# A change to a kernel

A Trainium2 kernel in raw Bass. Each change is traced through the code before it is run; then its result is given, and at the end why.

## The inputs

The reference program's inputs, by name, type and shape:

~~~text
x: float32 [16, 128, 256]
ctx_512: float32 [16, 128, 128]
itok_BxS2xS_0_7: int32 [16, 128, 128]
L0_attn_Wq: float32 [256, 256]
L0_attn_bq: float32 [256]
L0_attn_Wk: float32 [256, 256]
L0_attn_bk: float32 [256]
L0_attn_Wv: float32 [256, 256]
L0_attn_bv: float32 [256]
L0_attn_Wo: float32 [256, 256]
L0_attn_bo: float32 [256]
L0_xattn_proj_in: float32 [8, 512, 256]
L0_xattn_proj_out: float32 [8, 256, 512]
L0_ffn_weight: float32 [256, 256]
~~~

## The kernel

This version passes the check below. Parts that the changes do not touch are left out, as marked.

~~~python
from contextlib import ExitStack
import concourse.bass as bass
from concourse import mybir
ALU = mybir.AluOpType
ACT = mybir.ActivationFunctionType
AX_X = mybir.AxisListType.X
F32 = mybir.dt.float32
BF16 = mybir.dt.bfloat16
F16 = mybir.dt.float16
I32 = mybir.dt.int32
P = 128
BATCH, SEQ, D = 16, 128, 256
HEADS = 16
DH = D // HEADS
TOPK = 32
EXPERTS, HIDDEN = 8, 512
CD = D // P
CH = HIDDEN // P
UB = 2
UT = UB * SEQ
UNITS = BATCH // UB
HG = P // DH
GROUPS = HEADS // HG
TILES = UB * GROUPS
QB = P // HG
BLOCKS = SEQ // QB
FREE_BLOCKS = TOPK // QB
HALF = BLOCKS // 2
STRIP = 32
STRIPS = [slice(i, i + STRIP) for i in range(0, P, STRIP)]
SH = STRIP // DH
VW = DH + 1
SCALE = DH ** -0.5
EPS = 1e-5
MASKED = -1e30
TAKEN = -3e38
ROUND = 1.5 * 2.0 ** 23
QPOS, QNEG = 7, 8
RING_STEPS = 2 * EXPERTS
STAGED = 2
RING = 6
EXPONENT = 1 << 23
def keys(j):
    return QB * (j + 1)
def pitch(half):
    return QB * (HALF * (half + 1) - 1)
def score_at(j):
    half, i = divmod(j, HALF)
    return (HI_FROM if half else 0) + pitch(half) * i
def prob_at(j):
    return 64 * j if j < HALF else 64 * HALF + P * (j - HALF)
P_COLS = prob_at(BLOCKS)
SEL_FROM = prob_at(FREE_BLOCKS)
HI_FROM = pitch(0) * (HALF - 1) + keys(HALF - 1)
S_COLS = HI_FROM + pitch(1) * (HALF - 1) + keys(BLOCKS - 1)
LO_FROM = 512 - HI_FROM
ROUNDS = TOPK // 8
STAGES = 2 * ROUNDS - 1
SEL_GROUP = (BLOCKS - FREE_BLOCKS) // 2
SEL_STEPS = 2 * STAGES
def expert_steps():
    steps = [("L1", 0, 0), ("L1", 0, 1)]
    for e in range(1, EXPERTS):
        steps += [("L1", e, 0), ("L2", e - 1, 0), ("L1", e, 1), ("L2", e - 1, 1)]
    return steps + [("L2", EXPERTS - 1, 0), ("L2", EXPERTS - 1, 1)]
SLOTS = 4 * EXPERTS
STEADY = {
# ... lines 68 to 70 left out
    "spread_q": -11.5, "k": 24, "copy_k": -14.5, "v": 10, "copy_v": 34.5, "load_x": 16, "load_ctx": 33.25,
    "x_plus_bo": 15.75, "gate_sums": 30, "turn_o": 37, "copy_ot": 36.5, "out_proj": 38.75, "ln1_stats": 39.5,
    "rstd1": 38.75, "ln1_apply": 42, "turn_x1": 41.75, "x1t_high": 42, "x1t_low": 43, "gate_scale": 46.5,
    "experts": 44, "relu": 0, "h_low": 0, "gate_out": 0.5, "gated_add": 0.5, "ln2_stats": 77, "rstd2": 77.5,
    "ln2_apply": 79.75, "turn_x2": 80.5, "x2t_high": 78, "x2t_low": 80.75, "hadamard": 81, "quantise": 82.5,
    "to_q4": 84.25, "turn_q4": 86.75, "copy_q4t": 86.5, "ffn": 88.75, "ffn_scale": 88.5, "ffn_residual": 90,
    "ln3_stats": 98.5, "rstd3": 97.25, "ln3_apply": 100.5, "store": 112.5,
}
FIRST = STEADY | {
    "shift0": 2.5, "shift1": 1.25, "shift2": 0.5, "shift3": -0.25, "scores": -3, "copy_scores": -1.75, "select": 3,
    "copy_probs": 9, "k": -5.75, "x_plus_bo": 24.5, "gate_sums": 31.5, "experts": 42.5, "relu": 0.5, "gate_out": 1.5,
    "h_low": -3.5, "rstd1": 37.75, "copy_v": 5.75, "v": -4.25, "pace": 0.875, "rstd3": 98, "gated_add": 1,
    "turn_o": 36.5, "exp": 6.25, "copy_q4t": 84.5, "copy_k": -5.25, "x2t_high": 78.25, "normalise": 12.5,
    "quantise": 83.5, "load_xt": 3.5, "store": 124, "gate_scale": 48.75, "x1t_low": 42.5, "x2t_low": 82,
    "turn_q4": 86, "ln2_apply": 81.75, "ln2_stats": 76, "load_x": 20.25, "rstd2": 77, "copy_probs2": 9.75,
    "hadamard": 80.75, "copy_ot": 35.25, "spread_q": -14.5, "q": -16.5, "ffn_residual": 89.75, "copy_q": -9.75,
    "load_ctx": 29.25, "ln3_stats": 97, "ffn": 88, "ln1_apply": 41.75,
}
SECOND = STEADY | {
    "shift2": -1, "copy_scores": -4.75, "select": 4.5, "pace": 0.5, "copy_probs": 8.75, "ln1_apply": 42.5,
    "h_low": -0.5, "ffn": 90.25, "ffn_scale": 90, "spread_q": -14, "copy_q4t": 87.5, "ln1_stats": 41, "keep": 6.75,
    "x1t_high": 40.75, "shift3": -2, "turn_probs": 8.25, "turn_x1": 42, "x2t_low": 79.75, "out_proj": 38.5,
    "rstd3": 98.5, "ln3_stats": 99.75, "turn_o": 37.25, "load_ctx": 46.5, "ln2_stats": 75.75, "copy_ot": 37.5,
    "turn_q4": 87.75, "normalise": 13.5, "ln3_apply": 107.25, "copy_q": -10.5, "copy_probs2": 10.25, "load_x": 19,
    "gate_scale": 46.25, "rstd1": 36.75, "copy_v": 41.75, "gate_sums": 31.75, "quantise": 82, "load_xt": -10.5,
    "gated_add": -1, "copy_k": -20.25, "to_q4": 84.75, "k": 19, "turn_probs2": 9,
}
LAST = STEADY | {
    "shift2": 0, "normalise": 11.75, "x_plus_bo": 20.25, "gate_sums": 31.5, "experts": 43.75, "copy_probs": 8.75,
    "turn_probs2": 9, "shift1": 0.25, "copy_k": -11, "ffn": 94.75, "out_proj": 38.5, "attend": 13.5, "to_q4": 87.25,
    "rstd2": 76.75, "copy_scores": -6, "ffn_residual": 78.5, "exp": 5, "ffn_scale": 88, "turn_o": 37.25,
    "turn_x2": 77.5, "copy_q4t": 89.25, "ln3_stats": 99.25, "copy_v": 32, "rstd1": 39.25, "store": 116.25,
    "ln1_apply": 41, "ln2_apply": 76.75, "quantise": 85.25, "ln2_stats": 71.5, "v": 11.75, "load_xt": -11.75,
    "gate_scale": 49.75, "x2t_high": 82.5, "spread_q": -13.5, "rstd3": 98.75, "keep": 7.75, "copy_q": -12.25,
    "ln1_stats": 37.5, "hadamard": 81.5, "k": 25, "x2t_low": 81.25, "gate_out": -0.5,
}
PREP_SLOTS = 6.0
PREP = {
    "load_w": 14.5, "w_squares": 0.75, "w_sum": 1.5, "w_scale": 2.75, "w_high": 3.75, "w1_low": 1, "w2_low": 5.25,
    "ffn_abs": -8.25, "ffn_sum": 1, "ffn_ternary": 43.5,
}
AHEAD = {
    "load_xa": 6.25, "k": -0.25, "copy_k": -0.25, "v": 0.75, "copy_v": 1.25, "at1": 10, "at2": 13.75, "at3": 17.5,
    "at4": 24.5, "at5": 43.5, "at6": 55, "at7": 117.75,
}
TILE_STEPS = (("pe", "scores"), ("act", "copy_scores"), ("act", "exp"), ("dve", "keep"), ("pe", "attend"),
              ("dve", "normalise"))
UNIT_STEPS = (
    ("sp", "load_xt"), ("pe", "q"), ("act", "copy_q"), ("pe", "k"), ("act", "copy_k"), ("pe", "v"), ("act", "copy_v"),
    ("sp", "load_ctx"), ("sp", "load_x"), ("pool", "x_plus_bo"), ("pe", "turn_o"), ("act", "copy_ot"),
    ("pe", "out_proj"), ("dve", "ln1_stats"), ("pool", "rstd1"), ("dve", "ln1_apply"), ("pe", "turn_x1"),
    ("act", "x1t_high"), ("dve", "x1t_low"), ("dve", "gate_scale"),
    ("dve", "ln2_stats"), ("pool", "rstd2"), ("dve", "ln2_apply"), ("pe", "turn_x2"), ("act", "x2t_high"),
    ("dve", "x2t_low"), ("pe", "hadamard"), ("dve", "quantise"), ("act", "to_q4"), ("pe", "turn_q4"),
    ("act", "copy_q4t"), ("pe", "ffn"), ("dve", "ffn_scale"), ("pool", "ffn_residual"), ("dve", "ln3_stats"),
    ("pool", "rstd3"), ("act", "ln3_apply"), ("sp", "store"),
)
AHEAD_STEPS = (("sp", "load_xa"), ("pe", "k"), ("act", "copy_k"), ("pe", "v"), ("act", "copy_v"))
PREP_STEPS = (("sp", "load_w"), ("act", "w_squares"), ("pe", "w_sum"), ("dve", "w_scale"), ("act", "w_high"),
              ("pool", "w1_low"), ("pool", "w2_low"))
def build_schedule():
    placed = []
    def put(slot, engine, name, v, *args):
        placed.append((slot, (engine, name, v, args)))
    for v in range(UNITS):
        at = FIRST if v == 0 else SECOND if v == 1 else LAST if v == UNITS - 1 else STEADY
        base = SLOTS * v
        for i, (kind, e, z) in enumerate(expert_steps()):
            s = base + at["experts"] + i
            put(s, "pe", kind, v, e, z)
            if kind == "L1":
                put(s + at["relu"], "act", "relu", v, e, z)
                put(s + at["h_low"], "pool", "h_low", v, e, z)
            elif z == 1:
                put(s + at["gate_out"], "act", "gate_out", v, e)
                put(s + at["gated_add"], "pool", "gated_add", v, e)
        for k in range(TILES):
            tile = base + SLOTS // TILES * k + at[f"shift{k}"]
            put(tile, "dve", "first_max", v, k)
            for r in range(STAGES):
                put(tile + at["select"] + r // 2 * at["pace"], "dve", "select", v, k, r)
            for engine, name in TILE_STEPS:
                put(tile + at[name], engine, name, v, k)
            for half, n in enumerate(("", "2")):
                put(tile + at["turn_probs" + n], "pe", "turn_probs", v, k, half)
                put(tile + at["copy_probs" + n], "act", "copy_probs", v, k, half)
            put(base + at["spread_q"] + k, "pool", "spread_q", v, k)
        for b in range(UB):
            put(base + at["gate_sums"] + b, "dve", "gate_sums", v, b)
        for engine, name in UNIT_STEPS:
            if v == 0 or (engine, name) not in AHEAD_STEPS:
                put(base + at[name], engine, name, v)
        if v > 0:
            for engine, name in AHEAD_STEPS:
                put(AHEAD[f"at{v}"] + AHEAD[name], engine, name, v)
    for e in range(EXPERTS):
        for engine, name in PREP_STEPS:
            first = PREP_SLOTS * e
            if name == "load_w":
                first = max(0, first - PREP_SLOTS * STAGED + max(PREP["w1_low"], PREP["w2_low"]) - PREP["w_squares"])
            put(first + PREP[name], engine, name, 0, e)
    for engine, name in (("act", "ffn_abs"), ("pe", "ffn_sum"), ("dve", "ffn_ternary")):
        put(PREP[name], engine, name, 0)
    return [step for _, step in sorted(placed, key=lambda x: x[0])]
SCHEDULE = build_schedule()
def decoder_layer(nc, x, xt, ctx_w, itok, wqt, bq, wkt, bk, wvt, bv, wot, bo, w1t, w2t, ffnt,
                  c_ident, c_hadamard, c_causal, c_heads, out):
    with ExitStack() as stack:
        def sb(name, shape, dt=F32):
            return stack.enter_context(nc.sbuf_tensor(name, shape, dt))
        def sem(name):
            return stack.enter_context(nc.semaphore(name))
        def bank(name):
            return stack.enter_context(nc.psum_tensor(name, [P, 512], F32))
        wq_sb, wk_sb, wv_sb, wo_sb = (sb(n, [P, CD, D]) for n in ("wq_sb", "wk_sb", "wv_sb", "wo_sb"))
        bq_sb, bk_sb, bv_sb = (sb(n, [P, CD]) for n in ("bq_sb", "bk_sb", "bv_sb"))
        bo_sb = sb("bo_sb", [P, D])
        w1_hi, w1_lo = (sb(n, [P, EXPERTS, CD, HIDDEN], F16) for n in ("w1_hi", "w1_lo"))
        w2_hi, w2_lo = (sb(n, [P, EXPERTS, CH, D], F16) for n in ("w2_hi", "w2_lo"))
        w1_raw = sb("w1_raw", [P, STAGED, CD, HIDDEN])
        w2_raw = sb("w2_raw", [P, STAGED, CH, D])
        w_sq = sb("w_sq", [P, EXPERTS, 2])
        w_ms = sb("w_ms", [P, EXPERTS, 2])
        w_half = sb("w_half", [P, EXPERTS, 2], I32)
        w_pow = sb("w_pow", [P, EXPERTS, 2])
        w_inv = sb("w_inv", [P, EXPERTS, 2])
        w_undo = sb("w_undo", [P, EXPERTS])
        had_h = sb("had_h", [P, CD, D], F16)
        tern_sb = sb("tern_sb", [P, CD, D], BF16)
# ... lines 200 to 223 left out
        xb_sb = sb("xb_sb", [P, UB, D])
        t1 = sb("t1", [P, UB, D])
        t3 = sb("t3", [P, UB, D])
        stats = sb("stats", [P, 3, UB, 6])
        meanvar = sb("meanvar", [P, 3, UB, 2])
        var_eps = sb("var_eps", [P, 3, UB])
        rstd = sb("rstd", [P, 3, UB])
        minus_mean = sb("minus_mean", [P, 3, UB])
        x1 = sb("x1", [P, UB, D])
        x1t_hi, x1t_lo = sb("x1t_hi", [P, CD, UT], F16), sb("x1t_lo", [P, CD, UT], F16)
        x2 = sb("x2", [P, UB, D])
        x2t_hi, x2t_lo = sb("x2t_hi", [P, CD, UT], F16), sb("x2t_lo", [P, CD, UT], F16)
        out_sb = sb("out_sb", [P, UB, D])
        had_sb, ffn_sb = out_sb, x2
        ctx_sb = sb("ctx_sb", [P, UB, SEQ])
        itok_sb = sb("itok_sb", [P, UB, SEQ], I32)
        gate_part = sb("gate_part", [P, UB, EXPERTS, SEQ], BF16)
        gate_raw = sb("gate_raw", [P, UB, EXPERTS])
        gate = sb("gate", [P, UB, EXPERTS])
        h_raw = sb("h_raw", [P, 2, 2, UT])
        h_hi, h_lo = sb("h_hi", [P, 2, CH, UT], F16), sb("h_lo", [P, 2, CH, UT], F16)
# ... lines 245 to 255 left out
        ps_s = stack.enter_context(nc.psum_tensor("ps_s", [P, 1024], F32))
# ... lines 257 to 263 left out
        w_squared, w_summed, w_step, w_high_ready, w1_low_step, w2_low_step, w2_low_ready, w_undo_step, had_cast = (
            sem(n) for n in ("w_squared", "w_summed", "w_step", "w_high_ready", "w1_low_step", "w2_low_step",
                             "w2_low_ready",
                             "w_undo_step", "had_cast"))
        s_xt, s_xa, s_x, s_ctx, s_store = sem("xt_loaded"), sem("xa_loaded"), sem("x_loaded"), sem("ctx_loaded"), sem("out_stored")
        zeroed, pool_const, cast_done, ffn_prep, ffn_abs, ffn_sum = (
            sem("zeroed"), sem("pool_const"), sem("cast_done"), sem("ffn_prep"), sem("ffn_abs"), sem("ffn_sum"))
        q_ready, k_ready, v_ready, s_ready, pt_ready, pv_ready = (
            sem(n) for n in ("q_ready", "k_ready", "v_ready", "s_ready", "pt_ready", "pv_ready"))
        ot_ready, y_ready, x1t_ready, l1_done, l2_done = (
            sem(n) for n in ("ot_ready", "y_ready", "x1t_ready", "l1_done", "l2_done"))
        x2t_ready, xh_ready, q4t_ready, f_ready = (
            sem(n) for n in ("x2t_ready", "xh_ready", "q4t_ready", "f_ready"))
# ... lines 277 to 281 left out
        max_ready, nmax_ready, sel_step, p_ready, rsum_ready, o_ready = (
            sem(n) for n in ("max_ready", "nmax_ready", "sel_step", "p_ready", "rsum_ready", "o_ready"))
        t1_ready, t3_ready, gate_summed, gate_ready, go_done, acc_done = (
            sem(n) for n in ("t1_ready", "t3_ready", "gate_summed", "gate_ready", "go_done", "acc_done"))
        x1_ready, x2_ready, out_ready = sem("x1_ready"), sem("x2_ready"), sem("out_ready")
        stat_step = [sem(f"stat_step{i}") for i in range(3)]
        dve_held, pool_held, act_held, pe_held = (
# ... lines 289 to 291 left out
        spread_ready, xb_ready, h_low_done = sem("spread_ready"), sem("xb_ready"), sem("h_low_done")
        eps_added = [sem(f"eps_added{i}") for i in range(3)]
        rstd_ready = [sem(f"rstd_ready{i}") for i in range(3)]
        centred = [sem(f"centred{i}") for i in range(3)]
        MISC = {
            "q": (q_copied, 1, lambda k: 1), "k": (k_copied, 1, lambda k: 1), "v": (v_copied, 1, lambda k: 1),
            "attend": (o_ready, TILES, lambda k: k + 1), "turn_o": (ot_copied, 1, lambda k: 1),
            "out_proj": (t1_ready, 1, lambda k: 1), "turn_x1": (x1t_low, 1, lambda k: 1),
            "turn_x2": (x2t_low, 1, lambda k: 1),
            "hadamard": (quant_step, 4, lambda k: 3), "turn_q4": (q4t_copied, 1, lambda k: 1),
            "ffn": (f_scaled, 1, lambda k: 1),
        }
        def walk(engine, step, eng):
            for e, name, v, args in SCHEDULE:
                if e == engine:
                    step(name, v, *args)
        def wait(eng, s, value):
            if value > 0:
                eng.wait_ge(s, value)
        block = stack.enter_context(nc.Block())
        @block.sync
        def _(sp):
            def rows(a):
                return a.rearrange("(c p) n -> p c n", p=P)
            def load_xt(v):
                wait(sp, q_ready, v)
                if v == 1:
                    sp.wait_ge(k_ready, 1)
                    sp.wait_ge(v_ready, 1)
                sp.dma_start(xt_sb[:, :, :], rows(xt)[:, :, v * UT:(v + 1) * UT]).then_inc(s_xt, 16)
            def step(name, v, *args):
# ... lines 323 to 325 left out
                elif name == "load_xa":
                    wait(sp, k_ready, v if v > 1 else 0)
                    wait(sp, v_ready, v if v > 1 else 0)
                    sp.dma_start(xa_sb[:, :, :], rows(xt)[:, :, v * UT:(v + 1) * UT]).then_inc(s_xa, 16)
                elif name == "load_x":
# ... lines 331 to 345 left out
                elif name == "store":
                    sp.wait_ge(out_ready, v + 1)
                    sp.dma_start(out.rearrange("b s d -> s b d")[:, v * UB:(v + 1) * UB, :], out_sb[:, :, :])\
                        .then_inc(s_store, 16)
            sp.dma_start(wq_sb[:, :, :], rows(wqt)).then_inc(s_qk, 16)
            load_xt(0)
# ... lines 352 to 359 left out
            sp.dma_start(bo_sb[:, :], bo.rearrange("(a n) -> a n", a=1).broadcast_to([P, D])).then_inc(s_vo, 16)
            sp.sem_inc(s_store, 16)
            walk("sp", step, sp)
            sp.wait_ge(s_store, 16 * (UNITS + 1))
        CONSTS = 5 * 16
        @block.gpsimd
        def _(pool):
# ... lines 367 to 369 left out
            nc.gpsimd.memset(pt_sb[:, :, :, :, :], 0.0).then_inc(pool_const, 1)
            pool.wait_ge(s_const, CONSTS)
            def step(name, v, *args):
                if name == "spread_q":
                    k, = args
                    b, g = divmod(k, GROUPS)
                    pool.wait_ge(q_copied, v + 1)
                    wait(pool, s_ready, TILES * (v - 1) + k + 1)
                    q_in = qt_sb[:, g, b * SEQ:(b + 1) * SEQ].rearrange("p (j a q) -> p j a q", a=1, q=QB)
                    nc.gpsimd.tensor_tensor(
# ... lines 380 to 382 left out
                elif name == "x_plus_bo":
                    pool.wait_ge(s_x, 16 * (v + 1))
                    if v == 0:
                        pool.wait_ge(s_vo, 64)
                    wait(pool, t1_ready, v)
                    for b in range(UB):
                        last = nc.gpsimd.tensor_tensor(xb_sb[:, b, :], x_sb[:, b, :], bo_sb[:, :], ALU.add)
                    last.then_inc(xb_ready, 1)
                elif name == "h_low":
                    e, z = args
                    i = RING_STEPS * v + 2 * e + z
                    pool.wait_ge(relu_done, 2 * i + 2)
                    wait(pool, l2_done, RING_STEPS * v + 2 * e - 2)
                    nc.gpsimd.tensor_tensor(h_lo[:, e % 2, 2 * z:2 * z + 2, :], h_raw[:, z, :, :],
                                            h_hi[:, e % 2, 2 * z:2 * z + 2, :], ALU.subtract)\
                        .then_inc(h_low_done, 1)
                elif name in ("w1_low", "w2_low"):
                    e, = args
                    i, raw, hi, lo, step_done, ready = (
                        (0, w1_raw, w1_hi, w1_lo, w1_low_step, w1_low_ready) if name == "w1_low" else
                        (1, w2_raw, w2_hi, w2_lo, w2_low_step, w2_low_ready))
                    pool.wait_ge(w_high_ready, 2 * e + i + 1)
                    nc.gpsimd.tensor_scalar(raw[:, e % STAGED, :, :], raw[:, e % STAGED, :, :],
                                            w_pow[:, e, i:i + 1], 1.0, ALU.mult, ALU.mult).then_inc(step_done, 1)
                    pool.wait_ge(step_done, e + 1)
                    nc.gpsimd.tensor_tensor(lo[:, e, :, :], raw[:, e % STAGED, :, :], hi[:, e, :, :],
                                            ALU.subtract).then_inc(ready, 1)
                elif name == "gated_add":
                    e, = args
                    pool.wait_ge(go_done, EXPERTS * v + e + 1)
                    prev = x1 if e == 0 else acc
                    wait(pool, acc_done, EXPERTS * v + e)
                    if e == 0:
                        wait(pool, x2_ready, v)
                    nc.gpsimd.tensor_tensor(acc[:, :, :], go_sb[:, e % 2, :, :], prev[:, :, :], ALU.add)\
                        .then_inc(acc_done, 1)
                elif name == "ffn_residual":
                    pool.wait_ge(f_scaled, v + 1)
                    wait(pool, out_ready, v)
                    nc.gpsimd.tensor_tensor(t3[:, :, :], f_sb[:, :, :], x2[:, :, :], ALU.add).then_inc(t3_ready, 1)
                elif name in ("rstd1", "rstd2", "rstd3"):
                    i = int(name[-1]) - 1
                    pool.wait_ge(stat_step[i], 2 * (v + 1))
                    pool.sem_inc(pool_held, 1)
                    nc.gpsimd.tensor_scalar(var_eps[:, i, :], meanvar[:, i, :, 1], EPS, None, ALU.add)\
                        .then_inc(eps_added[i], 1)
                    if i == 2:
                        nc.gpsimd.tensor_scalar(minus_mean[:, i, :], meanvar[:, i, :, 0], -1.0, None, ALU.mult)\
                            .then_inc(eps_added[i], 1)
                    pool.wait_ge(eps_added[i], (2 if i == 2 else 1) * (v + 1))
                    nc.gpsimd.tensor_tensor(rstd[:, i, :], var_eps[:, i, :], minus_half[:, :], ALU.pow)\
                        .then_inc(rstd_ready[i], 1)
            walk("pool", step, pool)
        @block.scalar
        def _(act):
            act.wait_ge(s_const, CONSTS)
            act.activation(ident_h[:, :], ident[:, :], ACT.Copy)
            act.activation(causal_h[:, :], causal[:, :], ACT.Copy).then_inc(cast_done, 1)
            def layernorm_apply(i, dst, src, v, ready):
                act.wait_ge(rstd_ready[i], v + 1)
                for b in range(UB):
                    last = act.activation(dst[:, b, :], src[:, b, :], ACT.Identity, bias=minus_mean[:, i, b:b + 1])
                last.then_inc(centred[i], 1)
                act.wait_ge(centred[i], v + 1)
                for b in range(UB):
                    last = act.activation(dst[:, b, :], dst[:, b, :], ACT.Copy, scale=rstd[:, i, b:b + 1])
                last.then_inc(ready, 1)
            def step(name, v, *args):
                n = TILES * v + args[0] if name in ("exp", "copy_scores", "copy_probs") else None
                if name == "copy_q":
                    act.wait_ge(q_ready, v + 1)
                    wait(act, spread_ready, TILES * v)
                    for g in range(GROUPS):
                        last = act.activation(qt_sb[:, g, :], ps_misc[:, g * UT:(g + 1) * UT], ACT.Identity,
                                              bias=bq_sb[:, g:g + 1])
                    last.then_inc(q_copied, 1)
                elif name == "copy_k":
                    act.wait_ge(k_ready, v + 1)
                    wait(act, s_ready, TILES * (v - RING + 1))
# ... lines 462 to 471 left out
                    k, = args
                    wait(act, p_ready, n - 1)
                    act.wait_ge(s_ready, n + 1)
                    act.activation(s_sb[:, k % 2, :], ps_s[:, LO_FROM:LO_FROM + S_COLS], ACT.Copy).then_inc(s_copied, 1)
                elif name == "exp":
                    k, = args
                    act.wait_ge(max_ready, n + 1)
                    act.sem_inc(act_held, 1)
                    act.activation(neg_max[:, k % 2, :], top8[:, k % 2, :, 0], ACT.Copy, scale=-SCALE)\
                        .then_inc(nmax_ready, 1)
                    act.wait_ge(nmax_ready, n + 1)
                    wait(act, pt_ready, 2 * n - 2)
                    if n < TILES * UNITS - 1:
                        act.wait_ge(s_copied, n + 2)
                    for j in range(BLOCKS):
                        m, at = QB * (j + 1), prob_at(j)
                        dst = p_sb[:, k % 2, at:at + m] if j < FREE_BLOCKS else ps_e[:, at - SEL_FROM:at - SEL_FROM + m]
                        last = act.activation(dst, s_sb[:, k % 2, score_at(j):score_at(j) + m], ACT.Exp,
                                              bias=neg_max[:, k % 2, j:j + 1], scale=SCALE)
                    last.then_inc(e_ready, 1)
                elif name == "copy_probs":
                    k, half = args
                    rows = P if half else P // 2
                    act.wait_ge(pt_ready, 2 * n + half + 1)
                    wait(act, pv_ready, n - 1)
                    act.activation(
                        pt_sb[0:rows, k % 2, :, HALF * half:HALF * (half + 1), :].rearrange("p h j q -> p j h q"),
                        ps_pt[0:rows, :].rearrange("p (j h q) -> p j h q", h=HG, q=QB), ACT.Copy)\
                        .then_inc(pt_copied, 1)
                elif name == "ln3_apply":
                    act.wait_ge(s_store, 16 * (v + 1))
                    layernorm_apply(2, out_sb, t3, v, out_ready)
                elif name == "copy_ot":
                    act.wait_ge(ot_ready, v + 1)
                    if v == 0:
                        act.wait_ge(s_vo, 64)
                    for c in range(CD):
                        last = act.activation(ot_sb[:, c, :], ps_misc[:, c * UT:(c + 1) * UT], ACT.Identity,
                                              bias=bv_sb[:, c:c + 1])
                    last.then_inc(ot_copied, 1)
                elif name in ("x1t_high", "x2t_high"):
                    ready, dst, done = ((x1t_ready, x1t_hi, x1t_high) if name == "x1t_high"
                                        else (x2t_ready, x2t_hi, x2t_high))
                    act.wait_ge(ready, v + 1)
                    act.activation(dst[:, :, :], ps_misc[:, :].rearrange("p (c t) -> p c t", c=CD), ACT.Copy)\
                        .then_inc(done, 1)
                elif name == "relu":
                    e, z = args
                    i = RING_STEPS * v + 2 * e + z
                    act.wait_ge(l1_done, i + 1)
                    wait(act, l2_done, RING_STEPS * v + 2 * e - 2)
                    act.activation(h_hi[:, e % 2, 2 * z:2 * z + 2, :],
                                   ps_z[z][:, :].rearrange("p (c t) -> p c t", c=2), ACT.Relu)\
                        .then_inc(relu_done, 1)
                    wait(act, h_low_done, i - 1)
                    act.activation(h_raw[:, z, :, :],
                                   ps_z[z][:, :].rearrange("p (c t) -> p c t", c=2), ACT.Relu)\
                        .then_inc(relu_done, 1)
                elif name == "gate_out":
                    e, = args
                    act.wait_ge(l2_done, RING_STEPS * v + 2 * e + 2)
                    if e == 0:
                        act.wait_ge(gate_ready, v + 1)
                    wait(act, acc_done, EXPERTS * v + e - 1)
                    for b in range(UB):
                        last = act.activation(go_sb[:, e % 2, b, :], ps_o[e % 2][:, b * D:(b + 1) * D], ACT.Copy,
# ... lines 538 to 566 left out
        def _(pe):
            misc_before = [None]
            def take_misc(name, v, k=0):
                if misc_before[0] is not None:
                    s, per_unit, count, v0, k0 = misc_before[0]
                    pe.wait_ge(s, v0 * per_unit + count(k0))
                misc_before[0] = (*MISC[name], v, k)
            def project(w, x_in, ready):
                for g in range(GROUPS):
                    for c in range(CD):
                        last = pe.matmul(ps_misc[:, g * UT:(g + 1) * UT], w[:, c, g * P:(g + 1) * P],
                                         x_in[:, c, :], start=c == 0, stop=c == CD - 1)
                last.then_inc(ready, 1)
            def wait_for_x(v):
                if v == 0:
                    pe.wait_ge(s_xt, 16)
                else:
                    pe.wait_ge(s_xa, 16 * v)
                return xt_sb if v == 0 else xa_sb
            def rows_by(lhs_parts, rhs, ready):
                terms = [(lhs, c) for c in range(CD) for lhs in lhs_parts]
                for b in range(UB):
                    for n, (lhs, c) in enumerate(terms):
                        last = pe.matmul(ps_misc[:, b * D:(b + 1) * D], lhs[:, c, b * SEQ:(b + 1) * SEQ],
                                         rhs[:, c, :], start=n == 0, stop=n == len(terms) - 1)
                last.then_inc(ready, 1)
            def turn(src, idn, ready, dst):
                for c in range(CD):
                    for b in range(UB):
                        last = pe.transpose(dst[:, c * UT + b * SEQ:c * UT + (b + 1) * SEQ],
                                            src[:, b, c * P:(c + 1) * P], idn[:, :])
                last.then_inc(ready, 1)
            def step(name, v, *args):
# ... lines 600 to 616 left out
                elif name == "scores":
# ... lines 618 to 628 left out
                    for i in range(HALF):
                        for half in range(2):
                            j = HALF * half + i
                            to = LO_FROM + score_at(j)
                            for s, at in enumerate(STRIPS):
                                pe.matmul(ps_s[STRIPS[s ^ half], to:to + keys(j)],
                                          q_spread[at, k, j, :, :].rearrange("p h q -> p (h q)"),
                                          kt_sb[at, v % RING, g, b * SEQ:b * SEQ + keys(j)], start=i == 0, stop=True,
                                          skip_group_check=True)
                    for half in range(2):
                        to, step_by = LO_FROM + score_at(HALF * half) + keys(HALF * half), pitch(half) + QB
                        for s, at in enumerate(STRIPS):
                            own = ps_s[STRIPS[s ^ half], to - step_by:to + (HALF - 1) * step_by]\
                                .rearrange("p (i c) -> p i c", i=HALF)
                            last = pe.matmul(own[:, :, step_by - QB:step_by], ident_h[at, at],
                                             causal_h[at, :].rearrange("p (i c) -> p i c", i=HALF),
                                             start=False, stop=True, skip_group_check=True)
                    last.then_inc(s_ready, 1)
                elif name == "turn_probs":
# ... lines 648 to 651 left out
                    for i in range(HALF):
                        at = prob_at(HALF * half + i)
                        last = pe.transpose(ps_pt[:, i * P:(i + 1) * P], p_sb[:, k % 2, at:at + P], ident[:, :])
                    last.then_inc(pt_ready, 1)
                elif name == "attend":
# ... lines 657 to 668 left out
                elif name == "turn_o":
                    pe.wait_ge(o_ready, TILES * (v + 1))
                    turn(o_sb, ident, ot_ready, ps_misc)
                elif name == "out_proj":
                    pe.wait_ge(ot_copied, v + 1)
                    rows_by([ot_sb], wo_sb, y_ready)
                elif name == "turn_x1":
                    pe.wait_ge(x1_ready, v + 1)
                    turn(x1, ident, x1t_ready, ps_misc)
                elif name == "L1":
                    e, z = args
                    i = RING_STEPS * v + 2 * e + z
                    if e == 0 and z == 0:
                        pe.wait_ge(x1t_low, v + 1)
                    if v == 0:
                        pe.wait_ge(w1_low_ready, e + 1)
                    wait(pe, relu_done, 2 * i - 2)
                    for d in range(2):
                        at = (2 * z + d) * P
                        terms = [(w, x, c) for c in range(CD) for w, x in ((w1_lo, x1t_hi), (w1_hi, x1t_lo),
                                                                           (w1_hi, x1t_hi))]
                        for n, (w, x, c) in enumerate(terms):
                            last = pe.matmul(ps_z[z][:, d * UT:(d + 1) * UT], w[:, e, c, at:at + P], x[:, c, :],
                                             start=n == 0, stop=n == len(terms) - 1)
                    last.then_inc(l1_done, 1)
                elif name == "L2":
# ... lines 695 to 698 left out
                    pe.wait_ge(h_low_done, RING_STEPS * v + 2 * e + 2)
                    wait(pe, go_done, EXPERTS * v + e - 1)
                    if v == 0 and e == 0:
                        pe.wait_ge(w_step, 3 * EXPERTS - 2)
                        pe.wait_ge(ffn_prep, 1)
                    terms = [(h, w, c) for c in range(CH) for h, w in ((h_lo, w2_hi), (h_hi, w2_lo), (h_hi, w2_hi))]
# ... lines 705 to 734 left out
        def _(dve):
            V = nc.vector
            def layernorm_stats(i, src, v):
                for b in range(UB):
                    last = V.bn_stats(stats[:, i, b, :], src[:, b, :])
                last.then_inc(stat_step[i], 1)
                dve.wait_ge(stat_step[i], 2 * v + 1)
                dve.sem_inc(dve_held, 1)
                for b in range(UB):
                    last = V.bn_aggr(meanvar[:, i, b, :], stats[:, i, b, :])
                last.then_inc(stat_step[i], 1)
            def layernorm_apply(i, dst, src, v, ready):
                dve.wait_ge(rstd_ready[i], v + 1)
                dve.sem_inc(dve_held, 1)
                for b in range(UB):
                    last = V.tensor_scalar(dst[:, b, :], src[:, b, :], meanvar[:, i, b, 0:1], rstd[:, i, b:b + 1],
                                           ALU.subtract, ALU.mult)
                last.then_inc(ready, 1)
            def step(name, v, *args):
# ... lines 754 to 763 left out
                elif name == "select":
# ... lines 765 to 769 left out
                    for i, j in enumerate(range(FREE_BLOCKS, BLOCKS)):
                        m = QB * (j + 1)
                        t = taken[:, prob_at(j):prob_at(j) + m]
                        if r > 0 and i % SEL_GROUP == 0:
                            dve.wait_ge(sel_step, SEL_STEPS * n + 2 * (r - 1) + i // SEL_GROUP + 1)
                        if i % SEL_GROUP == 0:
# ... lines 776 to 778 left out
                        elif r == 0:
                            last = V.match_replace(t, top8[:, k % 2, j, :],
                                                   s_sb[:, k % 2, score_at(j):score_at(j) + m], TAKEN)
                        else:
                            last = V.match_replace(t, next8[:, j, :], t, TAKEN)
                        if i % SEL_GROUP == SEL_GROUP - 1:
                            last.then_inc(sel_step, 1)
                elif name == "keep":
                    k, = args
                    n = TILES * v + k
                    dve.wait_ge(e_ready, n + 1)
                    dve.wait_ge(sel_step, SEL_STEPS * (n + 1))
                    wait(dve, pt_ready, 2 * n - 2)
                    V.scalar_tensor_tensor(p_sb[:, k % 2, SEL_FROM:P_COLS], taken[:, SEL_FROM:P_COLS], TAKEN, ps_e,
                                           ALU.is_equal, ALU.mult).then_inc(p_ready, 1)
                elif name == "normalise":
                    k, = args
                    n = TILES * v + k
                    b, g = divmod(k, GROUPS)
                    dve.wait_ge(pv_ready, n + 1)
                    wait(dve, ot_ready, v)
                    pv = ps_misc[:, 0:HG * VW].rearrange("p (h c) -> p h c", c=VW)
                    V.reciprocal(rsum[:, :], pv[:, :, DH]).then_inc(rsum_ready, 1)
                    dve.wait_ge(rsum_ready, n + 1)
                    V.tensor_tensor(o_sb[:, b, g * P:(g + 1) * P].rearrange("p (h c) -> p h c", c=DH),
                                    pv[:, :, 0:DH],
                                    rsum[:, :].rearrange("p (h a) -> p h a", a=1).broadcast_to([P, HG, DH]),
                                    ALU.mult).then_inc(o_ready, 1)
                elif name == "ln1_stats":
                    dve.wait_ge(y_ready, v + 1)
                    dve.wait_ge(xb_ready, v + 1)
                    wait(dve, x1_ready, v)
                    V.tensor_tensor(t1[:, :, :], ps_misc[:, :].rearrange("p (b n) -> p b n", b=UB),
                                    xb_sb[:, :, :], ALU.add).then_inc(t1_ready, 1)
                    dve.wait_ge(t1_ready, v + 1)
                    layernorm_stats(0, t1, v)
                elif name == "ln1_apply":
                    wait(dve, x1t_ready, v)
                    wait(dve, acc_done, EXPERTS * (v - 1) + 1)
                    layernorm_apply(0, x1, t1, v, x1_ready)
                elif name == "gate_sums":
                    b, = args
                    dve.wait_ge(s_ctx, 32 * (v + 1))
                    for e in range(EXPERTS):
                        last = V.scalar_tensor_tensor(gate_part[:, b, e, :], itok_sb[:, b, :], float(e),
                                                      ctx_sb[:, b, :], ALU.is_equal, ALU.mult,
                                                      accum_out=gate_raw[:, b, e:e + 1])
                    last.then_inc(gate_summed, 1)
                elif name == "gate_scale":
                    dve.wait_ge(gate_summed, UB * (v + 1))
                    dve.wait_ge(w_undo_step, 2)
                    wait(dve, go_done, EXPERTS * v)
                    undo = w_undo[:, :].rearrange("p (b e) -> p b e", b=1).broadcast_to([P, UB, EXPERTS])
                    V.tensor_tensor(gate[:, :, :], gate_raw[:, :, :], undo, ALU.mult).then_inc(gate_ready, 1)
                elif name in ("x1t_low", "x2t_low"):
                    high, hi, lo, done = ((x1t_high, x1t_hi, x1t_lo, x1t_low) if name == "x1t_low"
                                          else (x2t_high, x2t_hi, x2t_lo, x2t_low))
                    dve.wait_ge(high, v + 1)
                    V.tensor_tensor(lo[:, :, :], ps_misc[:, :].rearrange("p (c t) -> p c t", c=CD), hi[:, :, :],
                                    ALU.subtract).then_inc(done, 1)
                elif name == "ffn_ternary":
                    dve.wait_ge(ffn_sum, 1)
                    V.tensor_scalar(wscale[:, :], ps_o[1][:, 0:D], 1.0 / D, 1e-5, ALU.mult, ALU.max)\
                        .then_inc(ffn_prep, 1)
                    dve.wait_ge(ffn_prep, 1)
                    for c in range(CD):
                        V.scalar_tensor_tensor(tmp_a[:, c, :], wscale[:, :], 0.5, ffn_sb[:, c, :], ALU.mult,
                                               ALU.is_lt)
                        last = V.scalar_tensor_tensor(tmp_b[:, c, :], wscale[:, :], -0.5, ffn_sb[:, c, :], ALU.mult,
# ... lines 848 to 852 left out
                elif name == "w_scale":
# ... lines 854 to 861 left out
                    V.tensor_scalar(w_pow[:, e, :].bitcast(I32), w_half[:, e, :], -float(EXPONENT),
                                    190.0 * EXPONENT, ALU.mult, ALU.add).then_inc(w_step, 1)
                    if e == EXPERTS - 1:
                        dve.wait_ge(w_step, 3 * EXPERTS)
                        V.tensor_scalar(w_inv[:, :, :].bitcast(I32), w_pow[:, :, :].bitcast(I32), -1.0,
                                        254.0 * EXPONENT, ALU.mult, ALU.add).then_inc(w_undo_step, 1)
# ... lines 868 to 870 left out
                elif name == "ln2_stats":
                    dve.wait_ge(acc_done, EXPERTS * (v + 1))
                    layernorm_stats(1, acc, v)
                elif name == "ln2_apply":
                    wait(dve, x2t_ready, v)
                    wait(dve, t3_ready, v)
                    if v == 0:
                        dve.wait_ge(ffn_prep, 3)
                    layernorm_apply(1, x2, acc, v, x2_ready)
                elif name == "quantise":
                    dve.wait_ge(xh_ready, v + 1)
                    wait(dve, t3_ready, v)
                    xh = ps_misc[:, :].rearrange("p (b n) -> p b n", b=UB)
                    V.tensor_reduce(amax[:, :], xh, AX_X, ALU.max, apply_absolute_value=True)\
                        .then_inc(quant_step, 1)
                    dve.wait_ge(quant_step, 4 * v + 1)
                    V.tensor_scalar(xscale[:, :], amax[:, :], 1e-5, 1.0 / QPOS, ALU.max, ALU.mult)\
                        .then_inc(quant_step, 1)
                    dve.wait_ge(quant_step, 4 * v + 2)
                    V.reciprocal(xscale_inv[:, :], xscale[:, :]).then_inc(inv_ready, 1)
                    dve.wait_ge(inv_ready, v + 1)
                    for b in range(UB):
                        last = V.tensor_scalar(rounded[:, b, :], xh[:, b, :], xscale_inv[:, b:b + 1], ROUND,
                                               ALU.mult, ALU.add)
                    last.then_inc(quant_step, 1)
                    dve.wait_ge(quant_step, 4 * v + 3)
                    V.tensor_scalar(clipped[:, :, :], rounded[:, :, :], ROUND - QNEG, ROUND + QPOS, ALU.max,
                                    ALU.min).then_inc(quant_step, 1)
                elif name == "ffn_scale":
                    dve.wait_ge(f_ready, v + 1)
                    wait(dve, t3_ready, v)
                    for b in range(UB):
                        last = V.scalar_tensor_tensor(f_sb[:, b, :], ps_misc[:, b * D:(b + 1) * D],
                                                      xscale[:, b:b + 1], wscale[:, :], ALU.mult, ALU.mult)
                    last.then_inc(f_scaled, 1)
                elif name == "ln3_stats":
                    dve.wait_ge(t3_ready, v + 1)
                    layernorm_stats(2, t3, v)
            V.memset(ps_s[:, :], 0.0).then_inc(s_zeroed, 1)
            for b in (taken, p_sb):
                last = V.memset(b[:], 0.0)
            last.then_inc(zeroed, 1)
            dve.wait_ge(zeroed, 1)
            walk("dve", step, dve)
_INPUTS = ["x", "xt", "ctx_w", "itok", "wqt", "bq", "wkt", "bk", "wvt", "bv", "wot", "bo", "w1t", "w2t", "ffnt",
           "c_ident", "c_hadamard", "c_causal", "c_heads"]
def kernel(x, ctx_512, itok_BxS2xS_0_7, L0_attn_Wq, L0_attn_bq, L0_attn_Wk, L0_attn_bk, L0_attn_Wv, L0_attn_bv,
           L0_attn_Wo, L0_attn_bo, L0_xattn_proj_in, L0_xattn_proj_out, L0_ffn_weight):
    import numpy as np
    import concourse.bacc as bacc
    from concourse import mybir as mb
    from concourse.bass_utils import run_bass_kernel_spmd
    had = np.array([[1.0]])
    while had.shape[0] < D:
        had = np.block([[had, had], [had, -had]])
    def by_chunk(bias):
        return np.asarray(bias).reshape(CD, P).T
    row, col = np.arange(P)[:, None], np.arange(P)[None, :]
    arrays = {
        "x": x, "xt": np.asarray(x).reshape(BATCH * SEQ, D).T, "ctx_w": np.asarray(ctx_512).transpose(0, 2, 1),
        "itok": np.asarray(itok_BxS2xS_0_7).transpose(0, 2, 1),
        "wqt": np.asarray(L0_attn_Wq).T, "bq": by_chunk(L0_attn_bq),
        "wkt": np.asarray(L0_attn_Wk).T, "bk": by_chunk(L0_attn_bk),
        "wvt": np.asarray(L0_attn_Wv).T, "bv": by_chunk(L0_attn_bv), "wot": np.asarray(L0_attn_Wo).T, "bo": L0_attn_bo,
        "w1t": np.asarray(L0_xattn_proj_in).transpose(0, 2, 1),
        "w2t": np.asarray(L0_xattn_proj_out).transpose(0, 2, 1),
        "ffnt": np.asarray(L0_ffn_weight).T,
        "c_ident": np.eye(P, dtype=np.float32),
        "c_hadamard": (had / np.sqrt(D)).astype(np.float32),
        "c_causal": np.tile(np.where(col[:, :QB] > row % QB, MASKED, 0.0), (1, HALF)).astype(np.float32),
# ... lines 941 to 944 left out
    args = [nc.dram_tensor(n, a.shape, mb.dt.from_np(a.dtype), kind="ExternalInput").ap() for n, a in arrays.items()]
    out = nc.dram_tensor("out", (BATCH, SEQ, D), mb.dt.float32, kind="ExternalOutput").ap()
# ... lines 947 to 950 left out
~~~

## The check

Each version is built for the chip and then run in the instruction-level simulator with its race detector on. The run must end, and the outputs must be finite and agree with the reference within bounds. A version can fail by a data race, a semaphore race, a deadlock, NaN or inf, wrong values, a read of memory that it has not written, or a refusal by the build. The simulator fills memory that was never written with NaN and refuses most reads of bytes that still belong to an earlier tile.

## Change 1, to the kernel above

~~~diff
--- before.py
+++ after.py
@@ -118,7 +118,7 @@
 UNIT_STEPS = (
     ("sp", "load_xt"), ("pe", "q"), ("act", "copy_q"), ("pe", "k"), ("act", "copy_k"), ("pe", "v"), ("act", "copy_v"),
     ("sp", "load_ctx"), ("sp", "load_x"), ("pool", "x_plus_bo"), ("pe", "turn_o"), ("act", "copy_ot"),
-    ("pe", "out_proj"), ("dve", "ln1_stats"), ("pool", "rstd1"), ("dve", "ln1_apply"), ("pe", "turn_x1"),
+    ("pe", "out_proj"), ("dve", "ln1_stats"), ("pool", "rstd1"), ("act", "ln1_apply"), ("pe", "turn_x1"),
     ("act", "x1t_high"), ("dve", "x1t_low"), ("dve", "gate_scale"),
     ("dve", "ln2_stats"), ("pool", "rstd2"), ("dve", "ln2_apply"), ("pe", "turn_x2"), ("act", "x2t_high"),
     ("dve", "x2t_low"), ("pe", "hadamard"), ("dve", "quantise"), ("act", "to_q4"), ("pe", "turn_q4"),
@@ -426,10 +426,10 @@
                     pool.sem_inc(pool_held, 1)
                     nc.gpsimd.tensor_scalar(var_eps[:, i, :], meanvar[:, i, :, 1], EPS, None, ALU.add)\
                         .then_inc(eps_added[i], 1)
-                    if i == 2:
+                    if i != 1:
                         nc.gpsimd.tensor_scalar(minus_mean[:, i, :], meanvar[:, i, :, 0], -1.0, None, ALU.mult)\
                             .then_inc(eps_added[i], 1)
-                    pool.wait_ge(eps_added[i], (2 if i == 2 else 1) * (v + 1))
+                    pool.wait_ge(eps_added[i], (2 if i != 1 else 1) * (v + 1))
                     nc.gpsimd.tensor_tensor(rstd[:, i, :], var_eps[:, i, :], minus_half[:, :], ALU.pow)\
                         .then_inc(rstd_ready[i], 1)
             walk("pool", step, pool)
@@ -498,6 +498,10 @@
                         pt_sb[0:rows, k % 2, :, HALF * half:HALF * (half + 1), :].rearrange("p h j q -> p j h q"),
                         ps_pt[0:rows, :].rearrange("p (j h q) -> p j h q", h=HG, q=QB), ACT.Copy)\
                         .then_inc(pt_copied, 1)
+                elif name == "ln1_apply":
+                    wait(act, x1t_ready, v)
+                    wait(act, acc_done, EXPERTS * (v - 1) + 1)
+                    layernorm_apply(0, x1, t1, v, x1_ready)
                 elif name == "ln3_apply":
                     act.wait_ge(s_store, 16 * (v + 1))
                     layernorm_apply(2, out_sb, t3, v, out_ready)
@@ -812,10 +816,6 @@
                                     xb_sb[:, :, :], ALU.add).then_inc(t1_ready, 1)
                     dve.wait_ge(t1_ready, v + 1)
                     layernorm_stats(0, t1, v)
-                elif name == "ln1_apply":
-                    wait(dve, x1t_ready, v)
-                    wait(dve, acc_done, EXPERTS * (v - 1) + 1)
-                    layernorm_apply(0, x1, t1, v, x1_ready)
                 elif name == "gate_sums":
                     b, = args
                     dve.wait_ge(s_ctx, 32 * (v + 1))
~~~

### Trace

1. Diff in order.
   - Hunk 1: `UNIT_STEPS` gives `ln1_apply` to `act` instead of `dve`; slots stay those in `STEADY`/`FIRST`/`SECOND`/`LAST`.
   - Hunk 2: Pool's `rstd1` now also writes `minus_mean[:, 0, :]` ([P, 2]) and raises `eps_added[0]` twice per unit; its wait becomes 2(v+1).
   - Hunk 3: ACT gains an `ln1_apply` branch using ACT's `layernorm_apply` on `x1`, `t1`, `centred[0]`, `x1_ready`.
   - Hunk 4: the DVE branch goes, with its waits on `x1t_ready` and `acc_done`, which hunk 3 repeats.

2. Hunk 2 counts. For i=0 the increments per unit are var_eps and minus_mean, so the totals are 2 at v=0, 8 at v=3, 16 at v=7, equal to `2 * (v + 1)`. For i=1 there is one increment and the wait is v+1; i=2 is unchanged. Could ACT read `minus_mean` early? `rstd_ready[0]` rises only from the pow, issued after `pool.wait_ge(eps_added[i], ...)` has seen both writes. That wait closes it.

3. Overwrites across units. DVE writes `t1` of unit v+1 after `wait(dve, x1_ready, v)` in its own numbering, so unit 1 needs `x1_ready` at 1. ACT raises `x1_ready` on the last second-pass activation, issued after `act.wait_ge(centred[i], v + 1)`, hence after the first pass has read `t1`. `meanvar`, `minus_mean` and `rstd` of slot 0 are rewritten only behind that next `ln1_stats`. These buffers are ordered.

4. Writes to `x1`. The first pass writes `x1` and the second rewrites it. Old readers are PE's `turn_x1` and Pool's `gated_add` at e=0. `wait(act, x1t_ready, v)` covers the first; `wait(act, acc_done, EXPERTS * (v - 1) + 1)` asks 1 at v=1 and 49 at v=7, the count after the previous unit's e=0 add, and covers the second. New readers start behind `x1_ready`, or behind `go_done`, which depends on it through L1 and L2.

5. Operand legality. `x1` and `t1` are F32 in SBUF, with [P,1] bias and scale operands, which the Trainium skill's ScalarE page allows in SBUF; the `[P, 3, UB]` tile `minus_mean` has a row for i=0. `centred` has three semaphores. Nothing here is refused.

6. Does the new engine's queue order allow the step where it now stands? `walk` emits ACT's steps in slot order, and each `act.wait_ge` blocks what follows. The dependence is `ln1_apply` (ACT) → `x1_ready` → `turn_x1` (PE, `pe.wait_ge(x1_ready, v + 1)`) → `x1t_ready` → `x1t_high` (ACT, `act.wait_ge(ready, v + 1)`). So ACT must carry `ln1_apply` before `x1t_high` in every unit.
   - v=0, `FIRST`: `ln1_apply` 41.75, `x1t_high` 42 from `STEADY`. Right order.
   - v=2..6, `STEADY`: both 42. `sorted` with a slot key is stable, and `UNIT_STEPS` lists `ln1_apply` first. Right order.
   - v=7, `LAST`: 41 against 42. Right order.
   - v=1, `SECOND`: `"ln1_apply": 42.5` against `"x1t_high": 40.75`. With base 32 these are slots 74.5 and 72.75, so `x1t_high` comes first on ACT.

7. Unit 1 followed through. ACT reaches `x1t_high` and waits for `x1t_ready` ≥ 2. Only `turn_x1` raises it, once per unit; unit 0 gave 1. PE's unit 1 `turn_x1` waits for `x1_ready` ≥ 2. Unit 0 gave 1, and the second increment is now ACT's own `ln1_apply`, 1.75 slots later in the queue ACT is blocked on. Before the change DVE, another queue, raised it, so the inversion of slots did no harm. Is there another source of `x1_ready`? The printed lines show none; the DVE branch that held it is removed. The cycle is closed.

8. Remaining places. DVE loses only its own branch; `x1t_low` waits on `x1t_high` and would stall with it. Other ACT order in unit 0 does not matter to this finding. Parts of `kernel` and `step` are left out, but the schedule tables, `walk` and the four waits of the cycle are printed.

9. Weighing. Data ordering, counts and operands look sound. The cycle in unit 1 is met on every timing, because it lies in one engine's program order. The forecast is a deadlock: ACT waiting at unit 1's `x1t_high` for PE's `turn_x1`, which waits for an `ln1_apply` still behind it on ACT.

Verdict before the run: it deadlocks (chance of passing: 3 in 100).

### Result

The version deadlocked.

~~~text
DeadlockException: Deadlock detected!
simulate(): machine quiescent with 15 timeline(s) still parked — deadlock:
  Core 0: ACT waits for PE, PE waits for ACT.
  Core 0: ACT is stuck at I-1533 (Activation, kernel.py:520): x1t_ready (Sem134) is 1 and must be >= 2. PE I-4548 (Matmult, kernel.py:600) would add 1, but comes 3 instructions after I-4545, where PE is stuck; 6 more instructions would add to it.
  Core 0: PE is stuck at I-4545 (Matmult, kernel.py:600): x1_ready (Sem168) is 1 and must be >= 2. ACT I-1545 (Activation, kernel.py:448) would add 1, but comes 8 instructions after I-1533, where ACT is stuck; 6 more instructions would add to it.
  Core 0: PL is stuck at I-370 (EventSemaphore, just before kernel.py:417): go_done (Sem166) is 6 and must be >= 7. ACT I-1537 (Activation, kernel.py:541) would add 1, but comes 3 instructions after I-1533, where ACT is stuck; 57 more instructio
~~~

## Trying a fix

Steps 6 and 7 found it. In the message ACT is at I-1533, unit 1's `x1t_high`, with `x1t_ready` 1 of 2; PE is at I-4545 with `x1_ready` 1 of 2, and its producer I-1545 lies 8 instructions later on ACT.

~~~diff
--- before.py
+++ after.py
@@ -88,5 +88,5 @@
 }
 SECOND = STEADY | {
-    "shift2": -1, "copy_scores": -4.75, "select": 4.5, "pace": 0.5, "copy_probs": 8.75, "ln1_apply": 42.5,
+    "shift2": -1, "copy_scores": -4.75, "select": 4.5, "pace": 0.5, "copy_probs": 8.75, "ln1_apply": 40.75,
     "h_low": -0.5, "ffn": 90.25, "ffn_scale": 90, "spread_q": -14, "copy_q4t": 87.5, "ln1_stats": 41, "keep": 6.75,
     "x1t_high": 40.75, "shift3": -2, "turn_probs": 8.25, "turn_x1": 42, "x2t_low": 79.75, "out_proj": 38.5,
~~~

At 40.75 the stable sort puts `ln1_apply` directly before `x1t_high`. ACT reached that place in the failed run, and Pool, stopped at unit 0's seventh `gated_add` (slot 72.5), had passed unit 1's `rstd1` (68.75), so the new wait can be met. No count or buffer changes. The other units already have the right order. The remaining risk is an ACT inversion in a later unit, resting on left-out lines; it weighs little. Chance of passing: 90 in 100.

The patched version deadlocked.

~~~text
DeadlockException: Deadlock detected!
simulate(): machine quiescent with 14 timeline(s) still parked — deadlock:
  Core 0: PE waits for ACT, ACT waits for PE.
  Core 0: PE is stuck at I-5370 (Matmult, kernel.py:600): x1_ready (Sem168) is 2 and must be >= 3. ACT I-1778 (Activation, kernel.py:448) would add 1, but comes 9 instructions after I-1765, where ACT is stuck; 5 more instructions would add to it.
  Core 0: ACT is stuck at I-1765 (EventSemaphore, just before kernel.py:497): pt_ready (Sem130) is 24 and must be >= 25. PE I-5379 (Matmult, kernel.py:658) would add 1, but comes 8 instructions after I-5370, where PE is stuck; 39 more instructions would add to it.
[cut]
~~~

### A second try, on top of the first

The first fault is gone: `x1_ready` is now 2. A second cycle that it hid shows in unit 2. PE at I-5370, `turn_x1`, needs 3 from I-1778, the end of ACT's `ln1_apply`. ACT at I-1765 is 9 instructions ahead of it, in `copy_probs`: 25 = 2 * 12 + 1, so unit 3, tile 0, half 0. Its `turn_probs` transpose, I-5379, comes 8 instructions after I-5370. `turn_x1` stands at 64 + 41.75 = 105.75; change 1 made it depend on ACT. The transposes must precede it. Unit 1 has `turn_x1` at 42 and passed, so the like `turn_probs` of unit 2 likely sorts below 42. The value 42 in `STEADY` supplies that order for units 2 to 6, where moving `ln1_apply` would rest on unit 7's other `copy_probs` offset too.

~~~diff
--- before.py
+++ after.py
@@ -71,5 +71,5 @@
     "spread_q": -11.5, "k": 24, "copy_k": -14.5, "v": 10, "copy_v": 34.5, "load_x": 16, "load_ctx": 33.25,
     "x_plus_bo": 15.75, "gate_sums": 30, "turn_o": 37, "copy_ot": 36.5, "out_proj": 38.75, "ln1_stats": 39.5,
-    "rstd1": 38.75, "ln1_apply": 42, "turn_x1": 41.75, "x1t_high": 42, "x1t_low": 43, "gate_scale": 46.5,
+    "rstd1": 38.75, "ln1_apply": 42, "turn_x1": 42, "x1t_high": 42, "x1t_low": 43, "gate_scale": 46.5,
     "experts": 44, "relu": 0, "h_low": 0, "gate_out": 0.5, "gated_add": 0.5, "ln2_stats": 77, "rstd2": 77.5,
     "ln2_apply": 79.75, "turn_x2": 80.5, "x2t_high": 78, "x2t_low": 80.75, "hadamard": 81, "quantise": 82.5,
~~~

PE should transpose the next unit's first probabilities before it waits for `x1_ready`, so ACT can finish `copy_probs` and reach `ln1_apply`. `turn_probs` writes `ps_pt`, not `ps_misc`. At the tie on 42 the previous unit's `L2` for expert 7, z 0, also goes first; its `relu` and `h_low` have earlier slots. No count changes. The risk is a further inversion around unit 0 or unit 7, whose tile offsets differ and are partly left out. Chance of passing: 84 in 100.

The patched version passed the check.

The pass confirms both moves together; the run after the first try tested the `SECOND` edit alone, no run the `STEADY` edit alone, and the version was not run on a chip. The patch cures both cycles and keeps `ln1_apply` on ACT, giving up `turn_x1` ahead of expert 7's first `L2` from unit 2 on. "The other units already have the right order" is false beyond `x1t_high`: unit 2 deadlocked. That `turn_probs` sorts below 42 was guessed at left-out lines. The `STEADY` edit also moves `turn_x1` in units 0 and 7, since `FIRST` and `LAST` do not override it.

## Why change 1 failed

The rule comes from the code and the messages: an engine blocked in a wait cannot reach the later increment that would release it. Before change 1 `x1_ready` was raised from DVE's queue, so an ACT step that waited for a PE step behind `turn_x1` could stand ahead of `ln1_apply`'s slot without closing these cycles.

The second fault follows the same rule one queue further on. Once `ln1_apply` is on ACT, all that ACT does before it becomes a condition of `turn_x1`. No ACT step placed before `ln1_apply` may then wait for `turn_x1` or for a PE step placed after it. Comparing `ln1_apply` with `x1t_high` tests only the step that reads the result of `turn_x1`. `copy_probs` reads nothing of it: it belongs to the next unit's first tile, and depends on it only through PE's program order.

A chip would hang too (not run): each cycle lies in the emitted order and the waits, and the Trainium skill's page "Debugging Trainium Hangs" names an unsatisfiable set of semaphore waits as a cause of hangs.

The trace in hindsight. The forecast of a deadlock was right. Step 6 decided it by comparing two slots in every unit; the slots 74.5 and 72.75 hold on recounting, and step 7 followed the waits to the semaphores and values that the message prints. `eps_added[0]` reaches 16 at v=7, and `acc_done` asks 49 there.

Step 8 miscounts: the cycle has two waits, on `x1t_ready` and `x1_ready`, not four. It is also wrong that the schedule tables are printed: lines 68 to 70 of `STEADY` are left out, and the offsets `shift0` and `turn_probs`, on which the second cycle turns, are not among its printed entries. Step 6's "Right order" for v=2..6 is true of its pair, but the pair is not the whole test: the second run stopped in unit 2 at a `copy_probs` that the trace never compared with `ln1_apply`. Step 7's claim of no other source of `x1_ready` rested on the printed lines alone; the first message, with ACT I-1545 and 6 more instructions, agrees with it, one per remaining unit.

The first run never reached ACT's `ln1_apply` in unit 1, so it did not test step 4 across units. The patched version ran all units, and its pass agrees with steps 3 and 4.

To carry over. When a step moves to another engine's in-order queue under a fixed slot table, compare its slot in every per-unit table with the steps on the new engine that depend on it, directly or through another engine. Count program order as a dependence: a step of the next unit may wait for something queued behind the moved step's consumer.
